# A change to a kernel

A Trainium2 kernel in Tile for eight cores. Each change is traced through the code before it is run; then its result is given, and at the end why.

## The inputs

From the reference program:

~~~python
kernel_name = 'mk_macaron_d1_jaxref_r4_090946'
~~~

The reference program's inputs, by name, type and shape, before any split over the cores:

~~~text
L0_attn_x: bfloat16 [16, 512, 256]
L0_attn_Wq: bfloat16 [256, 256]
L0_attn_bq: bfloat16 [256]
L0_attn_Wk: bfloat16 [256, 256]
L0_attn_bk: bfloat16 [256]
L0_attn_Wv: bfloat16 [256, 256]
L0_attn_bv: bfloat16 [256]
L0_attn_Wf: bfloat16 [256, 256]
L0_attn_bf: bfloat16 [256]
L0_ffn_router_w: bfloat16 [256, 16]
L0_ffn_wg_r: bfloat16 [16, 256, 64]
L0_ffn_wu_r: bfloat16 [16, 256, 64]
L0_ffn_wd_r: bfloat16 [16, 64, 256]
L0_ffn_wg_s: bfloat16 [2, 256, 128]
L0_ffn_wu_s: bfloat16 [2, 256, 128]
L0_ffn_wd_s: bfloat16 [2, 128, 256]
~~~

## The kernel

This version passes the check below.

~~~python
import numpy as np
import concourse.bass as bass
import concourse.tile as tile
from concourse import mybir
from concourse.libnrt import ArmIdentity
from concourse.kernels.custom_comms.operand import get_peer_info
F32 = mybir.dt.float32
I32 = mybir.dt.int32
F16 = mybir.dt.float16
BF16 = mybir.dt.bfloat16
ALU = mybir.AluOpType
ACTF = mybir.ActivationFunctionType
AX = mybir.AxisListType
ENG = mybir.EngineType
NB = 2
NT = 4
D = 256
NE = 16
H = 16
HD = 16
EPS = 1e-5
def input_shard_spec():
    return {"L0_attn_x": (("core_a", "core_b", "hbm"), None, None)}
def _tables():
    base = 24.0 ** (1.0 / 8)
    slopes = (1.0 / base ** np.arange(1, 9, dtype=np.float32)).astype(np.float32)
    c = np.zeros((128, 2, 4, 512), np.float32)
    pos = np.arange(512, dtype=np.float32)
    tile_of = pos // 128
    upper = (pos % 128) >= 64
    for g in range(4):
        for h4 in range(4):
            h = g * 4 + h4
            fwd = h < 8
            s = 4.0 * float(slopes[h % 8]) * (1.0 if fwd else -1.0)
            hi = float(np.float16(s))
            lo = float(np.float16(s - hi))
            r = 32 * h4 + 16
            c[r, 0, g] = hi
            c[r + 1, 0, g] = lo
            c[r + 2, 0, g] = pos
            c[r + 3, 0, g] = pos
            c[r, 1, g] = pos
            c[r + 1, 1, g] = pos
            c[r + 2, 1, g] = -hi
            c[r + 3, 1, g] = -lo
            for kt in range(4):
                here = tile_of == kt
                qm = here & (~upper if fwd else upper)
                km = here & (upper if fwd else ~upper)
                c[r + 4 + kt, 0, g] = np.where(qm, -1600.0, 0.0)
                c[r + 4 + kt, 1, g] = np.where(km, 1.0, 0.0)
    return c.reshape(128, 4096).astype(np.float16)
def kernel(tc, ins, outs):
    nc = tc.nc
    x_in = ins["L0_attn_x"]
    out = outs[0]
    V, S, G, T = nc.vector, nc.scalar, nc.gpsimd, nc.tensor
    from contextlib import ExitStack
    with ExitStack() as es:
        ep = es.enter_context
        cp = ep(tc.sbuf_pool(name="const", bufs=1))
        wk = ep(tc.sbuf_pool(name="work", bufs=2))
        big = ep(tc.psum_pool(name="big", bufs=3))
        msc = ep(tc.psum_pool(name="msc", bufs=2))
        dr = ep(tc.tile_pool(name="dram", bufs=2, space=bass.MemoryType.DRAM))
        x_bf = cp.tile([128, NB, NT, D], BF16, name="x_bf")
        nc.sync.dma_start(out=x_bf[:, 0], in_=x_in[0].rearrange("(t p) d -> p t d", p=128))
        nc.sync.dma_start(out=x_bf[:, 1], in_=x_in[1].rearrange("(t p) d -> p t d", p=128))
        warm = cp.tile([128, 1], F32, name="warm")
        V.memset(warm[:], 0.0)
        S.activation(warm[:], warm[:], ACTF.Silu)
        const = nc.inline_tensor(_tables(), name="attn_tables")
        idc = nc.inline_tensor(np.eye(128, dtype=np.float16), name="ident_tab")
        identh = cp.tile([128, 128], F16, name="identh")
        nc.scalar.dma_start(out=identh[:], in_=idc[:])
        wr = cp.tile([128, 2, NE], BF16, name="wr")
        nc.scalar.dma_start(out=wr[:], in_=ins["L0_ffn_router_w"].rearrange("(k p) e -> p k e", p=128))
        idc32 = nc.inline_tensor(np.eye(128, dtype=np.float32), name="ident32_tab")
        identf = cp.tile([128, 128], F32, name="identf")
        nc.scalar.dma_start(out=identf[:], in_=idc32[:])
        selc = nc.inline_tensor(np.repeat(np.eye(16, dtype=np.float16), 64, axis=1), name="sel_tab")
        sel = cp.tile([16, 8, 128], F16, name="sel")
        nc.scalar.dma_start(out=sel[:].rearrange("e j m -> e (j m)"), in_=selc[:])
        wgs = cp.tile([128, 2, 2, 128], BF16, name="wgs")
        wus = cp.tile([128, 2, 2, 128], BF16, name="wus")
        for n in range(2):
            nc.sync.dma_start(out=wgs[:, :, n], in_=ins["L0_ffn_wg_s"][n].rearrange("(k p) m -> p k m", p=128))
            nc.sync.dma_start(out=wus[:, :, n], in_=ins["L0_ffn_wu_s"][n].rearrange("(k p) m -> p k m", p=128))
        wg = cp.tile([128, 2, NE, 64], BF16, name="wg")
        wu = cp.tile([128, 2, NE, 64], BF16, name="wu")
        for q in range(2):
            e0, e1 = 8 * q, 8 * q + 8
            for k in range(2):
                nc.sync.dma_start(out=wg[:, k, e0:e1], in_=ins["L0_ffn_wg_r"][e0:e1, k * 128:(k + 1) * 128].rearrange("e p m -> p e m"))
                nc.sync.dma_start(out=wu[:, k, e0:e1], in_=ins["L0_ffn_wu_r"][e0:e1, k * 128:(k + 1) * 128].rearrange("e p m -> p e m"))
        wds = cp.tile([128, 2, D], BF16, name="wds")
        nc.sync.dma_start(out=wds[:], in_=ins["L0_ffn_wd_s"].rearrange("n m d -> m n d"))
        wd = cp.tile([128, 8, D], BF16, name="wd")
        nc.sync.dma_start(out=wd[:], in_=ins["L0_ffn_wd_r"].rearrange("(j w) m d -> (w m) j d", w=2))
        bqk = cp.tile([128, 2, 4], BF16, name="bqk")
        G.memset(bqk[:], 0.0)
        wraw = cp.tile([128, 4, 2, D], BF16, name="wraw")
        for i, n in enumerate("qkvf"):
            nc.sync.dma_start(out=wraw[:, i], in_=ins["L0_attn_W" + n].rearrange("(k p) d -> p k d", p=128))
        for i, n in enumerate("qk"):
            src = ins["L0_attn_b" + n].rearrange("(g h d) -> h d g", g=4, h=4)
            for h4 in range(4):
                nc.sync.dma_start(out=bqk[32 * h4:32 * h4 + 16, i], in_=src[h4])
        bvf = cp.tile([1, 2, D], BF16, name="bvf")
        for i, n in enumerate("vf"):
            nc.sync.dma_start(out=bvf[:, i], in_=ins["L0_attn_b" + n].rearrange("(o d) -> o d", o=1))
        rzs = [cp.tile([128, 4, NT, 4], F32, name=f"rz{b}") for b in range(NB)]
        qks = [[cp.tile([128, 4, 512], F16, name=f"qk{i}{b}") for i in range(2)] for b in range(NB)]
        save = dr.tile([NB, 128, NT, D], F32, name="save", bufs=1)
        xr = [cp.tile([128, NT, D], F32, name=f"xr{b}") for b in range(NB)]
        vv = [cp.tile([128, NT, H, HD + 1], F16, name=f"vv{b}") for b in range(NB)]
        yb = [cp.tile([128, NT, D], BF16, name=f"yb{b}") for b in range(NB)]
        pieces = [(0, 0, 2), (0, 2, 4), (1, 0, 2), (1, 2, 4)]
        recv = [dr.tile([7, t1 - t0, 128, D], BF16, name=f"recv{n}", bufs=1) for n, (_, t0, t1) in enumerate(pieces)]
        def stats(srcs, s):
            n = NT * len(srcs)
            st = wk.tile([128, n, 6], F32, name="st" + s, bufs=1)
            mv = wk.tile([128, n, 2], F32, name="mv" + s, bufs=1)
            ve = wk.tile([128, n], F32, name="ve" + s, bufs=1)
            rs = wk.tile([128, n], F32, name="rs" + s, bufs=1)
            for t in range(n):
                V.bn_stats(st[:, t], srcs[t // NT][:, t % NT])
            for t in range(n):
                V.bn_aggr(mv[:, t], st[:, t])
            V.tensor_scalar_add(ve[:], mv[:, :, 1], EPS)
            nt = wk.tile([128, n], F32, name="nt" + s, bufs=1)
            V.tensor_scalar(rs[:].bitcast(I32), ve[:].bitcast(I32), -0.5, float(0x5F3759DF), op0=ALU.mult, op1=ALU.add)
            for _ in range(3):
                V.scalar_tensor_tensor(nt[:], rs[:], -0.5, rs[:], op0=ALU.mult, op1=ALU.mult)
                V.tensor_tensor(nt[:], nt[:], ve[:], op=ALU.mult)
                V.scalar_tensor_tensor(rs[:], nt[:], 1.5, rs[:], op0=ALU.add, op1=ALU.mult)
            return mv, rs
        def pre(fs, s):
            n = NT * len(fs)
            mv, rs = stats([f.src for f in fs], s)
            yield
            xls = []
            for f in fs:
                f.xh = wk.tile([128, 2, 512], F16, name=f"xt{f.b}", bufs=1)
                xls.append(wk.tile([128, 2, 512], F16, name="xl", bufs=2))
            for h in range(n // 2):
                f = fs[h // 2]
                o = 256 * (h % 2)
                ps = msc.tile([128, 2, 2, 128], F32, name="psr", tag="m", bufs=2)
                for i in range(2):
                    t = 2 * h + i
                    xn = wk.tile([128, D], F32, name="xn", bufs=4)
                    V.tensor_scalar(xn[:], f.src[:, t % NT], mv[:, t, 0:1], rs[:, t:t + 1], op0=ALU.subtract, op1=ALU.mult)
                    for k in range(2):
                        T.transpose(ps[:, k, i], xn[:, k * 128:(k + 1) * 128], identf[:])
                hv = f.xh[:, :, o:o + 256]
                pv = ps[:].rearrange("p k i n -> p k (i n)")
                S.copy(hv, pv)
                V.tensor_tensor(xls[h // 2][:, :, o:o + 256], pv, hv, op=ALU.subtract)
                yield
            pl = msc.tile([128, n, NE], F32, name="pl", tag="m", bufs=2)
            for t in range(n):
                m = 0
                for part in (fs[t // NT].xh, xls[t // NT]):
                    for k in range(2):
                        T.matmul(pl[:, t], part[:, k, t % NT * 128:(t % NT + 1) * 128], wr[:, k], start=(m == 0), stop=(m == 3))
                        m += 1
            shp = [128, n, NE]
            def tile(name, w=shp, dt=F32):
                return wk.tile(w, dt, name=f"{name}{n}", bufs=1 if n > NT else 2)
            lg = tile("lg")
            V.tensor_copy(lg[:], pl[:])
            top = tile("top", [128, n, 8])
            for t in range(n):
                V.max(top[:, t], lg[:, t])
            e = tile("e")
            V.tensor_tensor(e[:], lg[:], top[:, :, 0:1].to_broadcast(shp), op=ALU.subtract)
            S.activation(e[:], e[:], ACTF.Tanh, scale=0.5)
            mk = tile("mk")
            V.tensor_tensor(mk[:], lg[:], top[:, :, 1:2].to_broadcast(shp), op=ALU.is_ge)
            yield
            em = tile("em")
            V.tensor_scalar(em[:], e[:], -1.0, 1.0, op0=ALU.mult, op1=ALU.add)
            V.reciprocal(em[:], em[:])
            V.scalar_tensor_tensor(e[:], e[:], 1.0, em[:], op0=ALU.add, op1=ALU.mult)
            V.tensor_tensor(mk[:], mk[:], e[:], op=ALU.mult)
            ss = tile("ss", [128, n])
            dn = tile("dn", [128, n])
            V.reduce_sum(ss[:], e[:], axis=AX.X)
            V.reduce_sum(dn[:], mk[:], axis=AX.X)
            V.scalar_tensor_tensor(dn[:], ss[:], 1e-9, dn[:], op0=ALU.mult, op1=ALU.add)
            V.reciprocal(dn[:], dn[:])
            cm = tile("cm", shp, F16)
            fs[0].cmi = V.tensor_tensor(cm[:], mk[:], dn[:].unsqueeze(2).to_broadcast(shp), op=ALU.mult)
            yield
            for i, f in enumerate(fs):
                pc = msc.tile([16, NT * 128], F16, name="pc", tag="m", bufs=2)
                for t in range(NT):
                    T.transpose(pc[:, t * 128:(t + 1) * 128], cm[:, i * NT + t], identh[:])
                if f.ct is None:
                    f.ct = wk.tile([16, NT * 128], F16, name="ct" + s, bufs=2 if s == "x" else 1)
                ct = f.ct
                V.tensor_copy(ct[:], pc[:])
                cd = dr.tile([NE, NT * 128], F16, name="cd")
                nc.sync.dma_start(out=cd[:], in_=ct[:])
                if f.cb is None:
                    f.cb = wk.tile([128, 8, NT * 128], F16, name="cb")
                cv = cd[:].rearrange("(j w) n -> w j n", w=2)
                for w in range(2):
                    f.last = nc.sync.dma_start(out=f.cb[64 * w:64 * w + 64], in_=cv[w].partition_broadcast(64))
                yield
        class Ffn:
            def __init__(self, b, src, dst, silu, wide):
                self.b, self.src, self.dst, self.silu, self.wide = b, src, dst, silu, wide
                self.hp = {}
                self.hh = self.ct = self.cb = None
            def gu(self):
                if self.hh is None:
                    self.hh = wk.tile([128, 10, 512], F16, name="hh")
                hh = self.hh
                for j in range(10):
                    pr = big.tile([128, 2, 512], F32, name="pg", tag="sc", bufs=3)
                    pg = [pr[:, 0], pr[:, 1]]
                    for u in range(2):
                        for k in range(2):
                            if j < 2:
                                w = (wgs, wus)[u][:, k, j]
                            else:
                                w = (wg, wu)[u][:, k, 2 * (j - 2):2 * (j - 2) + 2].rearrange("p e m -> p (e m)")
                            T.matmul(pg[u], w, self.xh[:, k], start=(k == 0), stop=(k == 1))
                    th = wk.tile([128, 512], F32, name="th")
                    if self.silu:
                        S.activation(th[:], pg[0], ACTF.Silu)
                    else:
                        S.activation(th[:], pg[0], ACTF.Tanh, scale=0.5)
                        V.scalar_tensor_tensor(th[:], th[:], 1.0, pg[0], op0=ALU.add, op1=ALU.mult)
                    if j < 2:
                        V.tensor_tensor(hh[:, j], th[:], pg[1], op=ALU.mult)
                    else:
                        if j not in self.hp:
                            self.hp[j] = wk.tile([128, 512], F32, name="hp", bufs=14)
                        V.tensor_tensor(self.hp[j][:], th[:], pg[1], op=ALU.mult)
                    yield
            def scale(self, dve=()):
                for j in range(2, 10):
                    (V if j in dve else G).tensor_tensor(self.hh[:, j], self.hp[j][:], self.cb[:, j - 2], op=ALU.mult)
                    yield
            def down(self):
                for t in range(NT):
                    pd = msc.tile([128, 512], F32, name="pd", tag="m", bufs=2)
                    for j in range(10):
                        w = wds[:, j] if j < 2 else wd[:, j - 2]
                        T.matmul(pd[:, :D], self.hh[:, j, t * 128:(t + 1) * 128], w, start=(j == 0), stop=(j == 9))
                    V.scalar_tensor_tensor(
                        self.dst[:, t], pd[:, :D], 0.5 if self.silu else 0.25, self.src[:, t], op0=ALU.mult, op1=ALU.add)
                    yield
        def attn_out(b, ao):
            pt_ = msc.tile([128, 2, NT, 128], F16, name="pat", tag="m", bufs=2)
            for t in range(NT):
                for k in range(2):
                    T.transpose(pt_[:, k, t], ao[:, t, k * 128:(k + 1) * 128], identh[:])
            at = wk.tile([128, 2, 512], F16, name="at")
            S.copy(at[:].rearrange("p k n -> p (k n)"), pt_[:].rearrange("p k t n -> p (k t n)"))
            yield
            for t in range(NT):
                po = msc.tile([128, 512], F32, name="po", tag="m", bufs=2)
                for k in range(2):
                    T.matmul(po[:, :D], at[:, k, t * 128:(t + 1) * 128], wraw[:, 3, k], start=(k == 0), stop=False)
                T.matmul(po[:, :D], onesb[:], bvf[:, 1], start=False, stop=True)
                V.tensor_tensor(xr[b][:, t], po[:, :D], xr[b][:, t], op=ALU.add)
            yield
        def attn(b):
            mv, rs = stats([xr[b]], f"{b}")
            yield
            xh = wk.tile([128, 2, NT * 128], F16, name=f"xt{b}", bufs=1)
            hi = wk.tile([128, NT, D], F16, name="xh" + f"{b}", bufs=1)
            ps = msc.tile([128, NT, 2, 128], F16, name="pst", tag="m", bufs=2)
            for t in range(NT):
                V.tensor_scalar(hi[:, t], xr[b][:, t], mv[:, t, 0:1], rs[:, t:t + 1], op0=ALU.subtract, op1=ALU.mult)
                for k in range(2):
                    T.transpose(ps[:, t, k], hi[:, t, k * 128:(k + 1) * 128], identh[:])
            S.copy(xh[:].rearrange("p k (t n) -> p k t n", t=NT), ps[:].rearrange("p t k n -> p k t n"))
            yield
            qk = qks[b]
            nc.sync.dma_start(out=save[b], in_=xr[b][:])
            def proj(g, i):
                pq = msc.tile([128, 512], F32, name="pq", tag="m", bufs=2)
                for k in range(2):
                    T.matmul(pq[:], wqk[:, i, k, g].rearrange("p h d -> p (h d)"), xh[:, k], start=(k == 0), stop=(k == 1))
                V.scalar_tensor_tensor(qk[i][:, g], pq[:], bq32[:, i, g:g + 1], ctab[:, i, g], op0=ALU.add, op1=ALU.add)
            def vproj(h):
                pv = msc.tile([128, 2, D], F32, name="pv", tag="m", bufs=2)
                for i in range(2):
                    t = 2 * h + i
                    for k in range(2):
                        T.matmul(pv[:, i], xh[:, k, t * 128:(t + 1) * 128], wraw[:, 2, k], start=(k == 0), stop=False)
                    T.matmul(pv[:, i], onesb[:], bvf[:, 0], start=False, stop=True)
                S.copy(vv[b][:, 2 * h:2 * h + 2, :, 0:HD], pv[:].rearrange("p t (h d) -> p t h d", h=H))
            ao = wk.tile([128, NT, D], F16, name="ao")
            def scores(g):
                fwd = g < 2
                pts = [None] * NT
                for i, kts in enumerate(((0,), (1, 3), (2,)) if fwd else ((3,), (2, 0), (1,))):
                    spans = []
                    o = 0
                    for kt in kts:
                        n0 = kt * 128 if fwd else 0
                        n = 512 - kt * 128 if fwd else (kt + 1) * 128
                        spans.append((kt, o, n0, n))
                        o += n
                    pt = wk.tile([128, 4, o], BF16, name=f"pt{i}", bufs=3)
                    for hp in range(2):
                        sc = big.tile([128, 2, 512], F32, name="sc", tag="sc", bufs=3)
                        for kt, o0, n0, n in spans:
                            for h2 in range(2):
                                r = 32 * (hp * 2 + h2)
                                T.matmul(
                                    sc[:, h2, o0:o0 + n],
                                    qk[1][r:r + 32, g, kt * 128:(kt + 1) * 128],
                                    qk[0][r:r + 32, g, n0:n0 + n],
                                    start=True, stop=True,
                                )
                        S.activation(pt[:, 2 * hp:2 * hp + 2], sc[:, :, :o], ACTF.Exp, scale=0.25)
                        if hp:
                            for kt, o0, n0, n in spans:
                                dg = o0 if fwd else o0 + n - 128
                                G.affine_select(
                                    out=pt[:, :, dg:dg + 128], in_=pt[:, :, dg:dg + 128],
                                    compare_op=ALU.is_ge, fill=0.0, base=0,
                                    pattern=[[0, 4], [1 if fwd else -1, 128]],
                                    channel_multiplier=-1 if fwd else 1,
                                )
                                pts[kt] = (pt, n0 - o0)
                        yield pts
            def pv_(g, pts):
                fwd = g < 2
                pa = msc.tile([128, NT, 4, HD + 1], F32, name="pa", tag="m", bufs=2)
                for t in range(NT):
                    kts = list(range(t + 1)) if fwd else list(range(t, NT))
                    for h4 in range(4):
                        for i, kt in enumerate(kts):
                            pt, n0 = pts[kt]
                            T.matmul(
                                pa[:, t, h4], pt[:, h4, t * 128 - n0:t * 128 - n0 + 128], vv[b][:, kt, g * 4 + h4],
                                start=(i == 0), stop=(i == len(kts) - 1),
                            )
                rz = rzs[b][:, g]
                V.reciprocal(rz, pa[:, :, :, HD])
                V.tensor_tensor(
                    ao[:, :, g * 64:(g + 1) * 64].rearrange("p t (h d) -> p t h d", h=4),
                    pa[:, :, :, 0:HD], rz.unsqueeze(3).to_broadcast([128, NT, 4, HD]), op=ALU.mult,
                )
            proj(0, 0)
            proj(0, 1)
            yield
            prev = None
            for g in range(4):
                n = 0
                for cur in scores(g):
                    if n in (1, 2) and g < 3:
                        proj(g + 1, n - 1)
                    if n in (0, 3) and g == 0:
                        vproj(n // 3)
                    if n == 4 and prev is not None:
                        pv_(g - 1, prev)
                    n += 1
                    yield
                prev = cur
            yield
            pv_(3, prev)
            yield
            yield from attn_out(b, ao)
        def unsafe_rows():
            lim = wk.tile([128, 3, NB], F32, name="lim")
            for b in range(NB):
                v = rzs[b][:].rearrange("p g t h -> p (g t h)")
                V.reduce_max(lim[:, 0, b:b + 1], v, axis=AX.X)
                V.tensor_reduce(lim[:, 1, b:b + 1], v, axis=AX.X, op=ALU.min)
            V.tensor_scalar(lim[:, 0], lim[:, 0], 1e25, None, op0=ALU.is_gt)
            V.tensor_scalar(lim[:, 1], lim[:, 1], 1e-30, None, op0=ALU.is_lt)
            V.tensor_tensor(lim[:, 2], lim[:, 0], lim[:, 1], op=ALU.add)
            ones = wk.tile([128, 1], F32, name="ones")
            V.memset(ones[:], 1.0)
            pf = msc.tile([1, NB], F32, name="pf", tag="m", bufs=2)
            T.matmul(pf[:], ones[:], lim[:, 2], start=True, stop=True)
            cnt = wk.tile([1, 2], I32, name="cnt")
            with nc.allow_low_precision("row count"):
                V.reduce_sum(cnt[:, 0:1], pf[:], axis=AX.X)
            return nc.values_load(cnt[:, 0:1])
        def redo(b):
            nc.sync.dma_start(out=xr[b][:], in_=save[b])
            ao = wk.tile([128, NT, D], F16, name="ao")
            for h in range(H):
                g, r = h // 4, 32 * (h % 4)
                fwd = g < 2
                for t in range(NT):
                    k0, k1 = (0, (t + 1) * 128) if fwd else (t * 128, 512)
                    n = k1 - k0
                    ps = msc.tile([128, 512], F32, name="fs", tag="m", bufs=2)
                    T.matmul(ps[:, :n], qks[b][0][r:r + 32, g, t * 128:(t + 1) * 128], qks[b][1][r:r + 32, g, k0:k1], start=True, stop=True)
                    sf = wk.tile([128, 512], F32, name="th")
                    S.activation(sf[:, :n], ps[:, :n], ACTF.Copy, scale=0.25)
                    G.affine_select(
                        out=sf[:, :n], in_=sf[:, :n], compare_op=ALU.is_ge, fill=-1e30,
                        base=t * 128 - k0 if fwd else k0 - t * 128,
                        pattern=[[-1 if fwd else 1, n]], channel_multiplier=1 if fwd else -1,
                    )
                    nm = wk.tile([128, 1], F32, name="nm")
                    V.reduce_max(nm[:], sf[:, :n], axis=AX.X)
                    V.tensor_scalar_mul(nm[:], nm[:], -1.0)
                    pr = wk.tile([128, 512], F16, name="ctx")
                    S.activation(pr[:, :n], sf[:, :n], ACTF.Exp, bias=nm[:])
                    pp = msc.tile([128, 4, 128], F16, name="fp", tag="m", bufs=2)
                    for c in range(n // 128):
                        T.transpose(pp[:, c], pr[:, c * 128:(c + 1) * 128], identh[:])
                    pt = wk.tile([128, 4, 128], F16, name="pt2", bufs=3)
                    V.tensor_copy(pt[:, :n // 128], pp[:, :n // 128])
                    pa = msc.tile([128, HD + 1], F32, name="fa", tag="m", bufs=2)
                    for c in range(n // 128):
                        T.matmul(pa[:], pt[:, c], vv[b][:, k0 // 128 + c, h], start=(c == 0), stop=(c == n // 128 - 1))
                    rz = wk.tile([128, 1], F32, name="frz")
                    V.reciprocal(rz[:], pa[:, HD:HD + 1])
                    V.tensor_scalar(ao[:, t, h * HD:(h + 1) * HD], pa[:, 0:HD], rz[:], None, op0=ALU.mult)
            f = (e0, e1)[b]
            f.b = b
            run((attn_out(b, ao), ALL), (pre([f], f"{b}r"), ALL))
            gen = f.gu()
            f.hp = {}
            sc = f.scale()
            run((gen, 2), *[gen, sc] * 8)
            if b == 0:
                run((f.down(), ALL))
        def run(*steps):
            for st in steps:
                gen, n = st if isinstance(st, tuple) else (st, 1)
                for _ in range(n):
                    if next(gen, "end") == "end":
                        break
        ALL = 99
        f0 = Ffn(0, x_bf[:, 0], xr[0], True, True)
        f1 = Ffn(1, x_bf[:, 1], xr[1], True, True)
        p0, g0, g1 = pre([f0, f1], "x"), f0.gu(), f1.gu()
        s0, s1, d0, d1 = f0.scale((4, 6, 8)), f1.scale((4, 6, 8)), f0.down(), f1.down()
        run((p0, 7), (g0, 4), p0, g0, p0, (g0, ALL))
        with tc.issue_after(f0.last.ins):
            ctab = cp.tile([128, 2, 4, 512], F16, name="ctab")
            nc.sync.dma_start(out=ctab[:].rearrange("p i g n -> p (i g n)"), in_=const[:])
        for b in range(NB):
            G.memset(vv[b][:, :, :, HD:HD + 1], 1.0)
        onesb = cp.tile([1, 128], BF16, name="onesb")
        G.memset(onesb[:], 1.0)
        wqk = cp.tile([128, 2, 2, 4, 4, 32], BF16, name="wqk")
        G.memset(wqk[:], 0.0)
        for i in range(2):
            for k in range(2):
                G.tensor_copy(
                    wqk[:, i, k, :, :, 0:16],
                    wraw[:, i, k].rearrange("p (g h d) -> p g h d", g=4, h=4),
                )
        bq32 = cp.tile([128, 2, 4], F32, name="bq32")
        G.tensor_copy(bq32[:], bqk[:])
        run((s0, ALL), (g1, ALL), (s1, ALL))
        a0, a1 = attn(0), attn(1)
        run((d0, ALL), a0, (d1, 2), a0, (d1, 2), a0)
        run((a0, 6), (a1, 3), (a0, 18))
        e0 = Ffn(0, xr[0], yb[0], True, True)
        e1 = Ffn(1, xr[1], yb[1], True, True)
        p0, p1, g0, g1 = pre([e0], "0"), pre([e1], "1"), e0.gu(), e1.gu()
        s0, s1, d0, d1 = e0.scale(), e1.scale((8, 9)), e0.down(), e1.down()
        run((a0, 1), (a1, 2), a0, (a1, 2), a0, (a1, 2), a0)
        run(p0, (a1, 6), (p0, 2), (a1, 2), (p0, 2), (a1, 4), p0, (a1, 6))
        run((a1, 4))
        bad = unsafe_rows()
        run(p1)
        run((g0, 4), p1, (p1, 4), (g0, ALL), (s0, ALL))
        with tc.issue_after(e1.cmi.ins):
            run((g1, 2), *[g1, s1] * 8)
        run((d0, ALL))
        with tc.If(bad > 0):
            for b in range(NB):
                redo(b)
        where = {}
        for k in range(256):
            a = ArmIdentity(k, n=256)
            where[(k // 128, a.logical)] = a
        with tc.collective(replica_groups=[list(range(8))], shared_outs=[r[:] for r in recv], sems=len(pieces)) as cc:
            def collect(arm, n):
                b, t0, t1 = pieces[n]
                inc = 0
                for q in range(1, 8):
                    src = where[(int(arm) // 128, arm.logical + q)]
                    inc += get_peer_info(src.pa, arm.pa).peer_dma_mask.bit_count()
                cc.wait_inc(cc.sems[n], inc, acquire=[recv[n][:]])
                for q0, q1 in ((1, 5), (5, 8)):
                    nc.sync.dma_start(
                        out=out.rearrange("(q b) (t p) d -> b q t (p d)", b=NB, p=128)[b, q0:q1, t0:t1],
                        in_=recv[n][q0 - 1:q1 - 1].rearrange("q t p d -> q t (p d)"),
                    )
            for n, (b, t0, t1) in enumerate(pieces):
                if b:
                    run((d1, t1 - t0))
                nc.scalar.dma_start(out=out[b].rearrange("(t p) d -> p t d", p=128)[:, t0:t1], in_=yb[b][:, t0:t1])
                for arm in tc.SwitchCoreId([ENG.Pool, ENG.SP], n=256):
                    r = arm.logical % 8
                    if r:
                        dst = where[(int(arm) // 128, arm.logical - r)]
                        p = get_peer_info(arm.pa, dst.pa)
                        cc.remote_dma(
                            recv[n][r - 1].rearrange("t p d -> p t d"), yb[b][:, t0:t1], remote_sem=cc.sems[n],
                            pid=p.peer_pid, routing_id=p.peer_routing_id, dma_engine_mask=p.peer_dma_mask,
                        )
                    elif n == 0:
                        cc.wait_entry_barrier(synchronizes=[r[:] for r in recv])
                    else:
                        collect(arm, n - 1)
                        if n == len(pieces) - 1:
                            collect(arm, n)
~~~

## The check

Each version is built for the chip and then run in the instruction-level simulator with its race detector on. The run must end, and the outputs must be finite and agree with the reference within bounds. A version can fail by a data race, a semaphore race, a deadlock, NaN or inf, wrong values, a read of memory that it has not written, or a refusal by the build. The simulator fills memory that was never written with NaN and refuses most reads of bytes that still belong to an earlier tile. Tile gives a tile its slot at its first write; tiles of one tag take their slots in the order in which the code first writes them, while other ready work may be reordered; a deadlock over slots is found when the kernel is built.

## Change 1, to the kernel above

~~~diff
--- before.py
+++ after.py
@@ -79,9 +79,6 @@
         idc32 = nc.inline_tensor(np.eye(128, dtype=np.float32), name="ident32_tab")
         identf = cp.tile([128, 128], F32, name="identf")
         nc.scalar.dma_start(out=identf[:], in_=idc32[:])
-        selc = nc.inline_tensor(np.repeat(np.eye(16, dtype=np.float16), 64, axis=1), name="sel_tab")
-        sel = cp.tile([16, 8, 128], F16, name="sel")
-        nc.scalar.dma_start(out=sel[:].rearrange("e j m -> e (j m)"), in_=selc[:])
         wgs = cp.tile([128, 2, 2, 128], BF16, name="wgs")
         wus = cp.tile([128, 2, 2, 128], BF16, name="wus")
         for n in range(2):
@@ -142,7 +139,8 @@
             yield
             xls = []
             for f in fs:
-                f.xh = wk.tile([128, 2, 512], F16, name=f"xt{f.b}", bufs=1)
+                if f.xh is None:
+                    f.xh = wk.tile([128, 2, 512], F16, name=f"xt{f.b}", bufs=1)
                 xls.append(wk.tile([128, 2, 512], F16, name="xl", bufs=2))
             for h in range(n // 2):
                 f = fs[h // 2]
@@ -214,7 +212,7 @@
             def __init__(self, b, src, dst, silu, wide):
                 self.b, self.src, self.dst, self.silu, self.wide = b, src, dst, silu, wide
                 self.hp = {}
-                self.hh = self.ct = self.cb = None
+                self.xh = self.hh = self.ct = self.cb = None
             def gu(self):
                 if self.hh is None:
                     self.hh = wk.tile([128, 10, 512], F16, name="hh")
@@ -426,11 +424,12 @@
             f.b = b
             run((attn_out(b, ao), ALL), (pre([f], f"{b}r"), ALL))
             gen = f.gu()
-            f.hp = {}
-            sc = f.scale()
-            run((gen, 2), *[gen, sc] * 8)
             if b == 0:
-                run((f.down(), ALL))
+                f.hp = {}
+                sc = f.scale()
+                run((gen, 2), *[gen, sc] * 8)
+            else:
+                run((gen, AHEAD))
         def run(*steps):
             for st in steps:
                 gen, n = st if isinstance(st, tuple) else (st, 1)
@@ -438,6 +437,7 @@
                     if next(gen, "end") == "end":
                         break
         ALL = 99
+        AHEAD = 3
         f0 = Ffn(0, x_bf[:, 0], xr[0], True, True)
         f1 = Ffn(1, x_bf[:, 1], xr[1], True, True)
         p0, g0, g1 = pre([f0, f1], "x"), f0.gu(), f1.gu()
@@ -475,8 +475,7 @@
         run(p1)
         run((g0, 4), p1, (p1, 4), (g0, ALL), (s0, ALL))
         with tc.issue_after(e1.cmi.ins):
-            run((g1, 2), *[g1, s1] * 8)
-        run((d0, ALL))
+            run((g1, AHEAD))
         with tc.If(bad > 0):
             for b in range(NB):
                 redo(b)
@@ -497,10 +496,14 @@
                         out=out.rearrange("(q b) (t p) d -> b q t (p d)", b=NB, p=128)[b, q0:q1, t0:t1],
                         in_=recv[n][q0 - 1:q1 - 1].rearrange("q t p d -> q t (p d)"),
                     )
+            def store(q, b, t0, t1):
+                q.dma_start(out=out[b].rearrange("(t p) d -> p t d", p=128)[:, t0:t1], in_=yb[b][:, t0:t1])
             for n, (b, t0, t1) in enumerate(pieces):
+                if n == 2:
+                    run(*[g1, s1] * 8)
+                run(((d0, d1)[b], t1 - t0))
                 if b:
-                    run((d1, t1 - t0))
-                nc.scalar.dma_start(out=out[b].rearrange("(t p) d -> p t d", p=128)[:, t0:t1], in_=yb[b][:, t0:t1])
+                    store(nc.scalar, b, t0, t1)
                 for arm in tc.SwitchCoreId([ENG.Pool, ENG.SP], n=256):
                     r = arm.logical % 8
                     if r:
@@ -516,3 +519,5 @@
                         collect(arm, n - 1)
                         if n == len(pieces) - 1:
                             collect(arm, n)
+                if b == 0:
+                    store(nc.sync, b, t0, t1)
~~~

### Trace

1. The hunks, in order.
 - H1 drops `selc`, `sel` and one scalar-queue DMA.
 - H2 and H3 initialise `xh` to None and allocate the `xt{b}` tile only when it is None.
 - H4 makes `redo(0)` stop after gu and scale, with no `down`; `redo(1)` runs only three gu steps and keeps `f.hp`.
 - H5 adds `AHEAD = 3`.
 - H6 runs only three steps of `g1` before the If and removes the early `run((d0, ALL))`.
 - H7 and H8 run the rest of `g1` and `s1`, plus `d0`, inside the collective; the b=0 stores move to `nc.sync` after the switch, and the b=1 stores stay on `nc.scalar`.

2. H1: does anything read `sel`? The printed kernel names `sel` only in its allocation and its own DMA. The routing broadcast uses `f.cb` through `partition_broadcast(64)`. No reader is left behind, and the const pool shrinks by 2048 bytes per partition.

3. H2/H3: who writes `f.xh` before its first read? `pre` allocates it for f0, f1, e0 and e1 because `__init__` sets None, and `S.copy(hv, pv)` fills four 256-column halves per pair of batches (two per batch) before the router matmuls and `gu` read it. In `redo`, the same Ffn object already has `xh`, so `S.copy` rewrites the same tile instead of asking for a second one. That matters now, because `g1` reads `self.xh` at j=3..9 after the If. With the old line, `redo(1)` would have displaced the only `xt1` slot. With the new line the tile is the same on both branches, so both leave complete contents. The attention's `xt{b}` tile in the same tag has its last readers (proj, vproj) ahead of `pre([e1], "1")` writing, so slot order holds: f1, attn, e1.

4. H6: run `g1`. Three steps emit j=0, 1 and 2: `hh[:,0]`, `hh[:,1]` and `hp[2]`. The yield stands after the DVE multiply, so no PSUM tile `pr` stays half used across the If. `e1.cmi` is set by then, since `(p1, 4)` has run through the cm line. `issue_after` now covers fewer DVE instructions; the others keep their data dependencies.

5. H8, loop n==2: `[g1, s1] * 8`. First trip: g1 writes `hp[3]`, s1 reads `hp[2]` into `hh[:,2]`. Middle (fourth): g1 j=6, s1 j=5. Seventh: g1 j=9, s1 j=8. Eighth: g1 returns "end", s1 does j=9. All of `hh[:,2..9]` are written, and each hp is written before its scale. Then `d1` runs twice two steps, reading `hh[:,0..9]`.

6. If branch not taken: e0 has had `g0` and `s0` in full before the If, so `e0.hh` is complete. If taken: `redo(0)` refreshes `xr[0]` and runs gu and scale; `(gen, 2)` plus eight pairs gives j=0..9 and all eight scales. `redo(1)` refreshes `xr[1]`, `xh`, `ct` and `cb`, then writes `hh[:,0..1]` and `hp[2]`. Does `hp[2]` stay the object that `s1` reads? `if j not in self.hp` finds key 2, and `f.hp = {}` now stands only in the b==0 arm, so the write goes into the old tile. `s1` looks up `self.hp[j]` and `self.cb` late, and both are unchanged objects. This closes.

7. Could slots deadlock? Tag `hp` has 14 slots. Across the If only `e1.hp[2]` is held; e0's eight are finished by `s0`. `redo(0)` takes eight new ones, each released by its scale, and there are 13 for them. After the If, seven more are taken for e1. Tag `hh` has 2: e0 takes f0's slot, e1 takes f1's, and both are held until `d0` and `d1`. Nothing new asks for a third. Tag `cb` has 2 slots for e0 and e1; `redo` reuses them through `if f.cb is None`, and likewise `ct`. PSUM stays 3×2 banks for `sc` plus 2 for `m`, and `pd` and `pr` are released within each step.

8. `d0` in pieces: n=0 takes t=0,1; n=1 takes t=2,3; n=2 and n=3 take the same from `d1`. `run(((d0, d1)[b], t1 - t0))` passes a tuple (generator, 2), as `run` expects. Each step writes `yb[b][:, t]` from `xr[b][:, t]`, current on either branch. Remote DMA and store of piece n read exactly those two t values, after they have been emitted, so the tracker sees writer before reader.

9. The stores. At n=0 and n=1, `nc.sync` reads `yb[0][:, t0:t1]` and writes `out[b]`, the rows of q=0; `collect` writes q=1..7. These are disjoint DRAM rows. Types match the former scalar store, and a plain copy from SP is a legal HWDGE use. `yb[0]` is not written again after its four steps, so reading it late harms nothing. The Trainium skill's DMA page says that two DMAs on one queue are not ordered in completion; no store here relies on another.

10. Could the SP queue form a cycle? On rank 0 at n=1, SP runs `collect(arm, 0)`, which waits for the seven peers' piece 0, and only then the piece 1 store. Peers send piece 0 after their own `d0` and the entry barrier, which rank 0 reaches at n=0, before any collect. No peer waits for rank 0's store. GpSimd now runs scales (j=2..7) between the second and third switch; on rank 0 they may be delayed by a wait for piece 0, but that wait needs only peers' earlier work. Peers' piece 0 and 1 do not need `s1`. No cycle follows.

11. Semaphores: `cc.sems[n]` is one per piece, the increments per peer are unchanged, and piece n still has one wait. Ordinary DMAs after a switch already existed: the scalar stores at n=2 and n=3 follow `collect(arm, 0)`. How Tile joins ticks across arms for SP and Pool at top level is not printed; nothing shows it failing.

12. Operands: scale on GpSimd touches only SBUF (`hp`, `cb`, `hh`), as the PSUM page requires; j=8 and 9 go to DVE. `AHEAD` is bound before `redo` is called.

13. Weighing. The riskiest new access is `s1` and `g1` reading `hp[2]`, `cb` and `xh` after the If; it is closed by `if f.xh is None` and by `f.hp = {}` being confined to b==0. The remaining doubt is the SP and GpSimd work between switches inside the collective. No fault was found, so the forecast is that the version passes.

Verdict before the run: it passes the check (chance of passing: 82 in 100).

### Result

The version passed the check.

## Why change 1 passed

A near version read memory that it had not written, or went out of bounds:

~~~text
concourse.bass_interp.WorkerFailure: Worker process crashed during simulation: 1 (exit code 1), 2 (exit code 1), 3 (exit code 1), 4 (exit code 1), 5 (exit code 1), 6 (exit code 1), 7 (exit code 1), 8 (exit code 1)
Worker 1 raised RuntimeError: Attempt to read data for sbuf tensor xt1_5218 (id: 900) accessed memory that's potentially conflicting with
- xt1_1693 (line 142, id: 181)
(The other workers' errors are in this exception's `raised`, and on stderr.)
~~~

From that version to this one:

~~~diff
--- before.py
+++ after.py
@@ -140,5 +140,6 @@
             xls = []
             for f in fs:
-                f.xh = wk.tile([128, 2, 512], F16, name=f"xt{f.b}", bufs=1)
+                if f.xh is None:
+                    f.xh = wk.tile([128, 2, 512], F16, name=f"xt{f.b}", bufs=1)
                 xls.append(wk.tile([128, 2, 512], F16, name="xl", bufs=2))
             for h in range(n // 2):
@@ -212,5 +213,5 @@
                 self.b, self.src, self.dst, self.silu, self.wide = b, src, dst, silu, wide
                 self.hp = {}
-                self.hh = self.ct = self.cb = None
+                self.xh = self.hh = self.ct = self.cb = None
             def gu(self):
                 if self.hh is None:
~~~

The easiest place to break is `g1`, split around the If. Three steps run before it; seven more run in the collective and read `self.xh[:, k]` in `gu`, looked up late. In between, `redo(1)` runs `pre([f], ...)` on the same object `e1`.

In the near version `pre` always executed `f.xh = wk.tile(...)`. Building the If body therefore rebound `e1.xh` to a second `xt1` tile, written only inside the branch. The later `gu` steps then read a tile that the other path never wrote. The message shows that: a read of `xt1_5218` in memory that may still belong to `xt1_1693`, allocated at the `pre` line. Likely `xt1_5218` is the redo's tile and `xt1_1693` is `e1`'s earlier one, with the branch not taken; the message does not say so.

`if f.xh is None` with `self.xh = self.hh = ... = None` keeps one tile, written before the If and rewritten inside it. The deciding rule is the message's: the simulator refuses most reads that touch bytes still belonging to another tile. In the former kernel no `e1` gate step followed the If, so the rebinding was harmless. `self.hp` is protected likewise: `f.hp = {}` now runs only for `b == 0`. A taken branch: not run as far as the message shows.

On a chip. No chip run of this version is shown, and a pass in the simulator leaves that open.

The trace in hindsight. The forecast was right. Step 3 decided it, seeing that the old line would have displaced the only `xt1` slot; step 6 closed the same risk for `hp[2]` and `cb`.

Step 10 is false in "on rank 0 they may be delayed by a wait for piece 0": `cc.wait_inc` executes nothing and holds no engine, so GpSimd's scales do not wait there. The accesses to `recv[0]` wait, which are the SP loads in `collect`.

Step 11 rested on how Tile joins arms, which is not printed; the pass settles that doubt for the simulator, as it does step 13's about SP and GpSimd work between switches. Step 5 is mislabelled: the lines `if n == 2:` and `run(*[g1, s1] * 8)` stand in H7, not H8. The counts in steps 5, 7 and 8 recount correctly.

To carry over. When a generator is split around a runtime If whose body rebuilds the same object's fields, check each field the later steps look up: it must still name the tile written before the If, and not one written only inside the branch.
